# A change to a kernel

A Trainium2 kernel in raw Bass. Each change is traced through the code before it is run; then its result is given, and at the end why.

## The inputs

From the reference program:

~~~python
kernel_name = 'mk_flamingo_gated_d2_seqx_r4_119c44'
~~~

The reference program's inputs, by name, type and shape:

~~~text
x: float32 [4, 512, 256]
ctx_1024: float32 [4, 1601, 256]
g_xattn: float32 [2]
g_ffn: float32 [2]
L0_xattn_Wq_c: float32 [256, 256]
L0_xattn_bq_c: float32 [256]
L0_xattn_Wk_s: float32 [256, 256]
L0_xattn_bk_s: float32 [256]
L0_xattn_Wv_s: float32 [256, 256]
L0_xattn_bv_s: float32 [256]
L0_xattn_Wq_s: float32 [256, 256]
L0_xattn_bq_s: float32 [256]
L0_xattn_Wk_c: float32 [256, 256]
L0_xattn_bk_c: float32 [256]
L0_xattn_Wv_c: float32 [256, 256]
L0_xattn_bv_c: float32 [256]
L0_xattn_Wg: float32 [256, 512]
L0_xattn_bg: float32 [256]
L0_ffn_router_w: float32 [256, 8]
L0_ffn_up_w: float32 [8, 256, 1024]
L0_ffn_down_w: float32 [8, 1024, 256]
L1_xattn_Wq: float32 [256, 256]
L1_xattn_bq: float32 [256]
L1_xattn_Wk: float32 [256, 256]
L1_xattn_bk: float32 [256]
L1_xattn_Wv: float32 [256, 256]
L1_xattn_bv: float32 [256]
L1_xattn_Wo: float32 [256, 256]
L1_xattn_bo: float32 [256]
L1_ffn_gate_w: float32 [256, 8]
L1_ffn_gate_b: float32 [8]
L1_ffn_w1: float32 [8, 256, 1024]
L1_ffn_b1: float32 [8, 1024]
L1_ffn_w2: float32 [8, 1024, 256]
L1_ffn_b2: float32 [8, 256]
~~~

## The kernel

This version passes the check below. Parts that the changes do not touch are left out, as marked.

~~~python
from contextlib import ExitStack
import numpy as np
import concourse.bass as bass
from concourse import mybir
F32 = mybir.dt.float32
F16 = mybir.dt.float16
I32 = mybir.dt.int32
F32R = mybir.dt.float32r
ALU = mybir.AluOpType
ACT = mybir.ActivationFunctionType
AX = mybir.AxisListType
P = 128
BATCH, TOK, D = 4, 512, 256
CTX = 1601
KD = D // P
# ... lines 16 to 23 left out
E, H = 8, 1024
HT = H // P
# ... lines 26 to 28 left out
BLOCK = 256
BT = BLOCK // P
NB = BATCH * TOK // BLOCK
M = NB * BT
# ... lines 33 to 36 left out
_COLS = [
    ("bv_s", KD), ("bq_s", KD), ("bk_c", KD), ("bv_c", KD), ("bg", KD),
    ("bv1", KD), ("b1", E * HT), ("mixing", 2 * TT), ("gates", 4),
# ... lines 40 to 51 left out
class Signal:
    def __init__(self, sem):
        self.sem, self.count, self.at = sem, 0, {}
    def mark(self, name=None, by=1):
        self.count += by
        if name is not None:
            self.at[name] = self.count
        return self.sem, by
    def of(self, *name):
        return self.sem, self.at.get(name if len(name) > 1 else name[0], 0)
    def last(self):
        return self.sem, self.count
class Engine:
    def __init__(self, e):
        self.e, self.passed = e, {}
    def wait_ge(self, sem, value):
        if value > self.passed.get(sem.name, 0):
            self.e.wait_ge(sem, value)
            self.passed[sem.name] = value
class Nothing:
    def __enter__(self):
        return self
    def __exit__(self, *_):
        return False
class Count:
    def op(self, *_, **__):
        return self
    def branch(self, *_):
        return Nothing()
    def number(self, *_, **__):
        return 0
    matmul = transpose = activation = tensor_copy = tensor_tensor = tensor_scalar = scalar_tensor_tensor = op
    tensor_reduce = reciprocal = bn_stats = bn_aggr = memset = nop = then_inc = wait_ge = dma_start = op
    indirect_dma_start = reg_mov = reg_add = op
    If = Else = branch
    snap = value_load = number
class Ring:
    def __init__(self, banks):
        self.banks, self.n, self.bank, self.emptied = banks, 0, {}, {}
    def again(self):
        self.n, self.emptied = 0, {}
    def take(self, name, by, mark):
        i = self.n % len(self.banks)
        self.n += 1
        self.bank[name] = self.banks[i]
        signal, was = self.emptied.get(i, (by, None))
        self.emptied[i] = by, mark
        return self.banks[i], signal.of(was)
    def of(self, name):
        return self.bank.get(name, self.banks[0])
    def go_on(self, other):
        self.n = other.n
        self.emptied.update((i, e) for i, e in other.emptied.items() if i < min(len(self.banks), len(other.banks)))
def build(nc, t, out):
    ctx = ExitStack()
    with ctx:
        signals = []
        def signal(name):
            signals.append(Signal(ctx.enter_context(nc.semaphore(name))))
            return signals[-1]
        def sb(name, shape, dtype=F32, stack=ctx):
            return stack.enter_context(nc.sbuf_tensor(name, shape, dtype))
        def pair(name, shape, stack=ctx):
            whole = tuple(slice(None) for _ in shape)
            return sb(name + "_hi", shape, F32R, stack)[whole], sb(name + "_lo", shape, F32R, stack)[whole]
        ps = ctx.enter_context(nc.psum_tensor("banks", [P, 8, 512], F32))
        gen = Ring([ps[:, i, :] for i in (4, 5, 6)])
        mix_bank = ps[:, 7, :]
        small_in, half_in, b2_in = signal("small_in"), signal("half_in"), signal("b2_in")
        x_in = [signal(f"x_in{i}") for i in range(3)]
        rows_out = [signal(f"rows_out{i}") for i in range(2)]
        residual_out = [signal(f"residual_out{i}") for i in range(2)]
        stage_in = [signal(f"stage_in{i}") for i in range(6)]
        first_in = [signal(f"first_in{i}") for i in range(2)]
        other_in = signal("other_in")
        adding, added, other_there = signal("adding"), signal("added"), signal("other_there")
        folded, turned_x, projected, bias_row = signal("folded"), signal("turned_x"), signal("projected"), signal("bias_row")
        scored, turned_probs, mixed_up, turned_mix = (signal(n) for n in ("scored", "turned_probs", "mixed_up", "turned_mix"))
        back_scored, turned_pc, back_mixed = signal("back_scored"), signal("turned_pc"), signal("back_mixed")
        gate_in, turned_out, route_pe = signal("gate_in"), signal("turned_out"), signal("route_pe")
        turned_block, up_done, down_done = signal("turned_block"), signal("up_done"), signal("down_done")
        gates, his, row_out, exped, mix_out = (signal(n) for n in ("gates", "his", "row_out", "exped", "mix_out"))
        back_exped, gate_out, route_act = signal("back_exped"), signal("gate_out"), signal("route_act")
        hi_act, hi_dve, lo_dve, lo_pool = (signal(n) for n in ("hi_act", "hi_dve", "lo_dve", "lo_pool"))
        block_hi, activated, hidden_hi, y_out = (signal(n) for n in ("block_hi", "activated", "hidden_hi", "y_out"))
        set_up, los, normed, soft, back, combined = (signal(n) for n in ("set_up", "los", "normed", "soft", "back", "combined"))
        x_out, y_in, route_dve = signal("x_out"), signal("y_in"), signal("route_dve")
        block_lo, hidden_lo, handed = signal("block_lo"), signal("hidden_lo"), signal("handed")
        powers, base_out, zeroed = signal("powers"), signal("base_out"), signal("zeroed")
        small = sb("small", [P, NCOL])
        small_p = pair("small_pair", [P, PAIRED[1] - PAIRED[0]])
        b2 = sb("b2", [E, D])
        stage = sb("stage", [P, 3, STAGE])
        tanh_g = sb("tanh_g", [P, 4])
        half_bg = sb("half_bg", [P, KD])
        minus_half = sb("minus_half", [P, TT])
        half = sb("half_consts", [P, 3 * P + M], F16)
        before, ones, places, tiles_m = (half[:, i * P:i * P + n] for i, n in enumerate((P, P, P, M)))
        xn = sb("xn", [P, TT, ROW])[:, :, :]
        turned = pair("turned", [P, KD, TOK])
        chosen = sb("chosen", [P, NT, E], F16)
        earlier = sb("earlier", [P, NT + 1, E], F16)
        lists = sb("lists", [P, E * M])
        shared = [sb(f"onehot{i}", [P, E * P], F16) for i in range(2)]
        onehot = [s[:, :].rearrange("p (e q) -> p e q", e=E) for s in shared]
        pairwise = shared[0][:, :].bitcast(F32)
        above, same = (pairwise[:, i * TT * E * E:(i + 1) * TT * E * E].rearrange("p (t a b) -> p t a b", t=TT, a=E)
                       for i in range(2))
        logits_row = shared[1][0:E, :].bitcast(F32)
        place = sb("place", [P, TT * E])
        place3 = pairwise[:, 0:E * M]
        place_i, part_i, tile_i = (sb(f"place_i{i}", [P, TT * E], I32) for i in range(3))
        part_h, tile_h = (sb(f"place_h{i}", [P, TT, E], F16) for i in range(2))
        tokens_at = sb("tokens_at", [P, TT, E, M], F16)
        list_i = sb("list_i", [P, E * M], I32)
        counts_i = sb("counts_i", [1, E], I32)
        logits = sb("logits", [P, TT, E])
        rank = sb("rank", [P, TT, E])
        peak = sb("peak", [P, TT])
        total = sb("total", [P, TT])
        stats, moments, rstd = ({w: sb(f"norm_{w}_{n}", [P, TT, *s]) for w in ("in", "out")}
                                for n, s in (("stats", [6]), ("moments", [2]), ("rstd", [1])))
        top, sums, rinv = (sb(n, [P, TT, 2]) for n in ("top", "sums", "rinv"))
        nbias = sb("nbias", [P, TT])
        top2, nbias2, sums2 = (sb(n, [P, 2, TT]) for n in ("top2", "nbias2", "sums2"))
        rinv2 = sb("rinv2", [P, 2, TT, 2])
        key_pull = pair("key_pull", [P, KD])
        offset = sb("offset", [P, KD])
        bias_dot = sb("bias_dot", [1, 1])
        rcol = sb("rcol", [P, TT])
        class Stage:
            pass
        def operand_memory(layer):
            o, o.stack, n = Stage(), ExitStack(), f"a{layer}_"
            o.stack = ExitStack()
            o.weights = pair(n + "weights", [P, t[f"aw{layer}"].shape[1]], o.stack)
            o.ctx_c = pair(n + "ctx_cols", [P, KD, CTXP], o.stack)
            o.ctx_r = pair(n + "ctx_rows", [P, CT, D], o.stack)
            return o
        def attention_memory(layer):
            m, n = Stage(), f"a{layer}_"
            st = m.stack = ExitStack()
            m.xl = [pair(n + "xl", [P, KD, TOK], st)]
            if layer == 1:
                m.y = pair(n + "y", [P, KD, TOK], st)
            m.s0, m.s1, m.s3, m.s4 = (pair(n + f"cols{i}", [P, KD, TOK], st) for i in range(4))
            m.xl.append(m.s3 if layer else m.xl[0])
            m.g = [m.s1, m.s4 if layer else m.s1]
            m.probs = [sb(n + f"probs{i}", [P, CTXP], F32, st) for i in range(2)]
            m.pt = [pair(n + f"probs_t{i}", [P, TOK], st) for i in range(3)] + [pair(n + "probs_t_tail", [P, P], st)]
            m.mixed = [sb(n + f"mixed{i}", [P, D], F32, st) for i in range(2)]
            m.work = sb(n + "work", [P, KD, TOK], F32, st)
            if layer == 0:
                m.pc = sb(n + "pc", [P, TT, TOK], F32, st)
            m.x = [sb(n + f"x{i}", [P, TT, D], F32, st) for i in range(3 if layer else 2)]
            m.rrow = m.work[0:1, 0, :]
            return m
        def expert_memory(layer):
            m, n = Stage(), f"m{layer}_"
            st = m.stack = ExitStack()
            m.ups = [pair(n + f"up{i}", [P, KD, H], st) for i in range(2)]
            m.downs = [pair(n + f"down{i}", [P, HT, D], st) for i in range(2)]
            m.first, m.other = (sb(n + w, [P, BT, ROW], F32, st)[:, :, :] for w in ("first_block", "other_block"))
            m.xt_first = [(turned[0][:, :, c], turned[1][:, :, c]) for c in (slice(0, BLOCK), slice(BLOCK, 2 * BLOCK))]
            m.xt_other = [pair(n + f"xt{i}", [P, KD, BLOCK], st) for i in range(2)]
            m.act = [sb(n + f"act_out{i}", [P, BLOCK], F32, st)[:, :] for i in range(3)]
            m.hidden = [pair(n + f"hidden{f}", [P, BLOCK], st) for f in range(HT)]
            m.y = sb(n + "y", [P, BT, D], F32, st)[:, :, :]
            m.w_first, m.w_last = ([sb(n + f"{w}{i}", [P, BT], F32, st)[:, :] for i in range(2)] for w in ("w_first", "w_last"))
            m.w_other = [sb(n + f"w_other{i}", [P, BT], F32, st)[:, :] for i in range(3)]
            m.i_last = [sb(n + f"i_last{i}", [P, BT], I32, st)[:, :] for i in range(2)]
            m.stage = [sb(n + f"stage{i}", [P, STAGE], F32, st)[:, :] for i in range(3 if layer else 1)]
# ... lines 224 to 249 left out
        def wt(layer, i, k, a=0, n=P):
# ... lines 251 to 258 left out
        slots_m = [Ring(list(enumerate([*own_stage, *exp[i].stage]))) for i in range(2)]
        staged = {}
        def source(piece):
# ... lines 262 to 272 left out
            layer, x, quarter = n
            if quarter < KD:
                return t[f"up{layer}"][x].rearrange("(k p) f -> p k f", p=P)[:, quarter, :], H
            a = (quarter - KD) * HT // 2
            return t[f"down{layer}"][x].rearrange("(f p) d -> p f d", p=P)[:, a:a + HT // 2, :], HT // 2 * D
        def target(piece):
# ... lines 279 to 289 left out
            else:
                layer, x, quarter = n
                if quarter < KD:
                    to, cut = exp[layer].ups[x % 2], (slice(None), quarter, slice(None))
                else:
                    a = (quarter - KD) * HT // 2
                    to, cut = exp[layer].downs[x % 2], (slice(None), slice(a, a + HT // 2), slice(None))
# ... lines 297 to 313 left out
        def fetch(q, piece, ring):
            src, n = source(piece)
            (i, slot), emptied = ring.take(piece, low(piece), piece)
            staged[piece] = i, slot[:, 0:n]
            q.wait_ge(*emptied)
            q.e.dma_start(slot[:, 0:n], src).then_inc(*stage_in[i].mark(piece, 16))
# ... lines 320 to 340 left out
        def convert(q, engine, pieces):
            for piece in pieces:
                if who(piece)[0] == engine:
                    high_part(q, piece)
                if who(piece)[1] == engine:
                    low_part(q, piece)
# ... lines 347 to 464 left out
        def tensor_fold(q, layer):
# ... lines 466 to 468 left out
            if layer:
                q.wait_ge(*y_out.of(0, E * NB - 1))
# ... lines 471 to 1130 left out
        def vector_finish_lists(q, layer):
# ... lines 1132 to 1135 left out
            spare = col("spare").unsqueeze(1).to_broadcast([P, E * NB, BT])
# ... lines 1137 to 1146 left out
        def sync_attention_0(q):
# ... lines 1148 to 1150 left out
            for piece in [("w", 0, 0), *first[0:4], ("w", 0, WKC // 2)]:
                fetch(q, piece, slots)
            for b in range(BATCH):
                if b == 0:
                    for piece in first[4:8]:
                        fetch(q, piece, slots)
                    sync_constants(q)
                    fetch(q, ("w", 0, WV // 2), slots)
                fetch(q, ("pick", b, 0), slots)
                if b == 0:
                    fetch(q, ("w", 0, WG // 2), slots)
# ... lines 1162 to 1166 left out
                fetch(q, ("pick", b, 1), slots)
                if b + 1 < BATCH:
                    for piece in context(0, b + 1):
                        fetch(q, piece, slots)
# ... lines 1171 to 1275 left out
        def vector_attention_0(q):
# ... lines 1277 to 1288 left out
            for b in range(BATCH):
                more = b + 1 < BATCH
                for i in range(TT + 2):
# ... lines 1292 to 1325 left out
                    elif i == 4:
# ... lines 1327 to 1330 left out
                        if more:
                            vector_measure(q, "in", 0, b + 1)
                    elif i == 5:
# ... lines 1334 to 1339 left out
                        if more:
# ... lines 1341 to 1343 left out
                pieces = context(0, b + 1) if more else []
                targets_free(q, b + 1)
                for which in range(2):
                    if which:
                        vector_back_queries(q, b, 1)
                        convert(q, "d", pieces[2:3])
                        if more:
# ... lines 1351 to 1369 left out
                if more:
                    vector_queries(q, 0, b + 1)
                vector_turn_out(q, b)
                if more:
                    vector_bias_column(q, 0, b + 1)
                vector_measure(q, "out", 0, b)
        def gpsimd_attention_0(q):
# ... lines 1377 to 1380 left out
            for b in range(BATCH):
                more = b + 1 < BATCH
# ... lines 1383 to 1385 left out
                if more:
                    gpsimd_power(q, "in", 0, b + 1)
                convert(q, "p", [("pick", b, 1)])
                pieces = context(0, b + 1) if more else []
# ... lines 1390 to 1393 left out
        def sync_attention_1(q):
            sync_x(q, 1, 0)
            for b in range(BATCH):
                if b:
                    for piece in context(1, b)[6:8]:
                        fetch(q, piece, slots)
# ... lines 1400 to 1404 left out
                if b + 1 < BATCH:
                    for piece in context(1, b + 1)[0:6]:
                        fetch(q, piece, slots)
        def tensor_attention_1(q):
# ... lines 1409 to 1413 left out
            for b in range(BATCH):
                more = b + 1 < BATCH
                for i in range(TT + 2):
# ... lines 1417 to 1431 left out
                    elif more and i == 5:
# ... lines 1433 to 1440 left out
                    elif more and i == 4:
                        tensor_turn_x(q, "xl", 1, b + 1)
                if more:
# ... lines 1444 to 1447 left out
                if more:
# ... lines 1449 to 1454 left out
        def scalar_attention_1(q):
# ... lines 1456 to 1459 left out
            for b in range(BATCH):
                more = b + 1 < BATCH
                pieces = context(1, b + 1) if more else []
                for i in range(TT + 2):
# ... lines 1464 to 1474 left out
                    elif more and i == 4:
                        q.wait_ge(*scored.of(1, b, TT - 1))
                        convert(q, "a", pieces[0:1])
                    elif more and i == 5:
# ... lines 1479 to 1487 left out
                    elif more and i == 4:
                        scalar_turn_x(q, "xl", 1, b + 1)
                if more:
# ... lines 1491 to 1496 left out
        def vector_attention_1(q):
# ... lines 1498 to 1503 left out
            for b in range(BATCH):
                more = b + 1 < BATCH
                for i in range(TT + 2):
# ... lines 1507 to 1523 left out
                    elif i == 4:
# ... lines 1525 to 1528 left out
                        if more:
                            vector_measure(q, "in", 1, b + 1)
                            vector_apply(q, "in", 1, b + 1)
                    elif more and i == 5:
# ... lines 1533 to 1537 left out
                    elif more and i == 4:
# ... lines 1539 to 1544 left out
                    vector_put(q, 1, b - 1, 3)
                if more:
                    vector_bias_column(q, 1, b + 1)
                vector_sum(q, b)
            vector_output(q, BATCH - 1)
            vector_measure(q, "out", 1, BATCH - 1)
        def gpsimd_attention_1(q):
            gpsimd_power(q, "in", 1, 0)
            for b in range(BATCH):
                pieces = context(1, b + 1) if b + 1 < BATCH else []
                if b:
                    convert(q, "p", context(1, b)[6:8])
                    gpsimd_power(q, "out", 1, b - 1)
                if pieces:
                    gpsimd_power(q, "in", 1, b + 1)
                    convert(q, "p", pieces[0:6])
            gpsimd_power(q, "out", 1, BATCH - 1)
        prefetched = [("w", 1, 0), ("w", 1, 1), *context(1, 0)]
        def ahead(layer, e):
            return prefetched[2 * e:2 * e + 2] if layer == 0 and 0 <= e < E - 1 else []
        def quarter(layer, e, n):
            return "ex", layer, e, n
        def numbered(e, j):
            return e * NB + j
        def core_over(layer):
            return x_out.of(layer, BATCH - 1, "all")
        def landed(layer, e, j):
            return other_there.of(layer, e, j) if j else first_in[e % 2].of(layer, e, j)
        def block_rows(layer, e, j):
            return exp[layer].other if j else exp[layer].first
        def block_xt(layer, e, j):
            return exp[layer].xt_other[j % 2] if j else exp[layer].xt_first[e % 2]
        def x_bank(j):
            return ps[:, 5, :] if j else ps[:, 7, :]
        def in_place(e, j):
            return numbered(e, j - 1) if j > 1 else numbered(e - 1, NB - 1) if j else numbered(e - 1, 0)
        def in_columns(e, j):
            return numbered(e, j - 2) if j > 2 else numbered(e - 1, NB - 1) if j else numbered(e - 2, 0)
        def weights_of_before(m, e, j):
            return m.w_other[(j - 1) % 3] if j > 1 else m.w_first[e % 2] if j else m.w_last[(e - 1) % 2]
        def counts(q, layer):
            q.wait_ge(*route_dve.of("count", layer))
            return [q.e.snap(q.e.value_load(counts_i[0:1, e:e + 1], min_val=0, max_val=BATCH * TOK)) for e in range(E)]
        def catch_up(q, own, before_):
            for s, n in zip(own, before_):
                if s.count > n:
                    if n:
                        q.e.wait_ge(s.sem, n)
                    q.e.nop().then_inc(s.sem, s.count - n)
        def blocks(q, layer, held, own, e, j, block):
            if j == NB:
                return
            before_, passed = [s.count for s in own], dict(q.passed)
            with q.e.If(held[e] > BLOCK * j):
                block(q, layer, e, j)
                blocks(q, layer, held, own, e, j + 1, block)
            with q.e.Else():
                catch_up(q, own, before_)
            q.passed = passed
        up_ring = Ring([ps[:, i, 0:BLOCK] for i in range(5)])
        y_bank = ps[:, 6, :]
        def tensor_down(q, layer, n, e, f):
            m = exp[layer]
            d, (h_hi, h_lo) = m.downs[e % 2], m.hidden[f]
            q.wait_ge(*ready(quarter(layer, e, KD + f // 4)))
            q.wait_ge(*hidden_lo.of(layer, n, f))
            q.wait_ge(*y_out.of(layer, n - 1))
            for i in range(BT):
                c = slice(i * P, (i + 1) * P)
                mm = three(q, y_bank[:, i * D:(i + 1) * D], (h_hi[:, c], h_lo[:, c]), (d[0][:, f, :], d[1][:, f, :]),
                           f == 0 and i == 0, f == HT - 1)
            mm.then_inc(*down_done.mark((layer, n, f)))
        def tensor_turn_block(q, layer, e, j):
            g = block_rows(layer, e, j)
            q.wait_ge(*landed(layer, e, j))
            q.wait_ge(*block_lo.of(layer, in_place(e, j)))
            for i in range(BT):
                for k in range(KD):
                    c = k * BLOCK + i * P
                    mm = q.e.transpose(x_bank(j)[:, c:c + P], g[:, i, k * P:(k + 1) * P], ident)
# ... lines 1625 to 1634 stand in the diff
                fs = slice(f * P, (f + 1) * P)
                for k in range(KD):
                    q.wait_ge(*ready(quarter(layer, e, k)))
                q.wait_ge(*block_lo.of(layer, n))
                q.wait_ge(*emptied)
# ... lines 1640 to 1650 stand in the diff
            tensor_turn_x(q, "r", layer, b)
            tensor_find(q, layer, b)
            tensor_choose(q, layer, b)
            tensor_place(q, layer, b)
            if layer:
                tensor_turn_weights(q, b)
                tensor_add_biases(q, b)
            for i in range(TT):
                tensor_put(q, layer, b, i)
            tensor_count(q, layer)
            held = counts(q, layer)
            q.wait_ge(*route_dve.of("listed", layer))
            tensor_turn_block(q, layer, 0, 0)
            for e in range(E):
                tensor_block(q, layer, e, 0)
                blocks(q, layer, held, own, e, 1, tensor_block)
            for f in range(HT):
                tensor_down(q, layer, E * NB - 1, E - 1, f)
        gelu = (ACT.Gelu_apprx_tanh, ACT.Gelu)
        def earlier_use(n, f, uses):
            return divmod(n * HT + f - uses, HT)
        def scalar_turn_block(q, layer, e, j):
            n = numbered(e, j)
            q.wait_ge(*turned_block.of(layer, n))
            q.wait_ge(*up_done.of(layer, in_columns(e, j), HT - 1))
            q.e.activation(block_xt(layer, e, j)[0], x_bank(j).rearrange("p (k t) -> p k t", k=KD), ACT.Copy).then_inc(
                *block_hi.mark((layer, n)))
        def scalar_y(q, layer, n, w):
            m = exp[layer]
            q.wait_ge(*down_done.of(layer, n, HT - 1))
            q.wait_ge(*handed.of("w", layer, n))
            q.wait_ge(*added.of(layer, n - 1))
            for i in range(BT):
                q.e.activation(m.y[:, i, :], y_bank[:, i * D:(i + 1) * D], ACT.Copy, scale=w[:, i:i + 1]).then_inc(
# ... lines 1685 to 1690 stand in the diff
                q.wait_ge(*hidden_lo.of(layer, *earlier_use(n, f, 3)))
                src = up_ring.of((layer, n, f))
                if layer == 0:
                    q.e.activation(a, src, gelu[0]).then_inc(*activated.mark((layer, n, f)))
                else:
                    q.e.activation(a, src, gelu[1], bias=col("b1", e * HT + f)).then_inc(*activated.mark((layer, n, f)))
# ... lines 1697 to 1707 stand in the diff
            q.wait_ge(*core_over(layer))
            convert(q, "a", [quarter(layer, 0, 0)])
            convert(q, "a", [quarter(layer, 0, 1)])
            scalar_turn_x(q, "r", layer, b)
            convert(q, "a", [quarter(layer, 0, 2)])
            scalar_find(q, layer, b)
            convert(q, "a", [quarter(layer, 0, 3)])
            scalar_choose(q, layer, b)
            if layer:
                scalar_turn_weights(q, b)
            held = counts(q, layer)
            scalar_turn_block(q, layer, 0, 0)
            for e in range(E):
                scalar_block(q, layer, e, 0)
                blocks(q, layer, held, own, e, 1, scalar_block)
            scalar_y(q, layer, E * NB - 1, exp[layer].w_last[(E - 1) % 2])
        def vector_turn_block(q, layer, e, j):
            m, n = exp[layer], numbered(e, j)
            q.wait_ge(*landed(layer, e, j))
            q.wait_ge(*y_out.of(layer, numbered(e, j - 3) if j > 3 else numbered(e - 1, NB - 2) if j else numbered(e - 2, NB - 1)))
            w = m.w_other[j % 3] if j else m.w_first[e % 2]
            q.e.tensor_copy(w, block_rows(layer, e, j)[:, :, D + e]).then_inc(*handed.mark(("w", layer, n)))
            hi, lo = block_xt(layer, e, j)
            q.wait_ge(*block_hi.of(layer, n))
            q.e.tensor_tensor(lo, x_bank(j).rearrange("p (k t) -> p k t", k=KD), f32(hi), ALU.subtract).then_inc(
                *block_lo.mark((layer, n)))
        def vector_keep_last(q, layer, e, j):
            m, n, o = exp[layer], numbered(e, j), e * M + j * BT
            if j == 0:
                q.wait_ge(*y_out.of(layer, numbered(e - 2, NB - 1)))
                q.wait_ge(*added.of(layer, n - 2))
            q.wait_ge(*handed.last())
            q.e.tensor_copy(m.w_last[e % 2], m.w_other[j % 3] if j else m.w_first[e % 2]).then_inc(*handed.mark(("w_last", layer, n)))
            q.e.tensor_copy(m.i_last[e % 2], list_i[:, o:o + BT]).then_inc(*handed.mark(("last", layer, n)))
# ... lines 1742 to 1765 stand in the diff
            vector_turn_x(q, "r", layer, b)
            vector_choose(q, layer, b)
            vector_weigh(q, layer, b)
            vector_place(q, layer, b)
            vector_mark(q, layer, b, 0)
            if layer:
                vector_add_biases(q, b)
            vector_put(q, layer, b, 0)
            vector_mark(q, layer, b, 1)
            vector_put(q, layer, b, 1)
            vector_mark(q, layer, b, 2)
            vector_mark(q, layer, b, 3)
            vector_put(q, layer, b, 2)
            vector_put(q, layer, b, 3)
            vector_finish_lists(q, layer)
            held = counts(q, layer)
            q.wait_ge(*rows_out[layer].of(layer, b))
            q.wait_ge(*residual_out[layer].of(layer, b))
            q.e.tensor_scalar(exp[layer].i_last[1], col("spare"), -1.0, None, ALU.add).then_inc(*handed.mark(("last", layer, -2)))
            vector_turn_block(q, layer, 0, 0)
            for e in range(E):
                vector_block(q, layer, e, 0)
                blocks(q, layer, held, own, e, 1, vector_block)
        others_begun, adds_begun = [0], [0]
        def gpsimd_gather(q, layer, e, j):
            g, there = block_rows(layer, e, j), other_in if j else first_in[e % 2]
            q.wait_ge(*turned_block.of(layer, in_place(e, j)))
            q.wait_ge(*handed.of("w", layer, in_place(e, j)))
            for i in range(BT):
                o = e * M + j * BT + i
                q.e.indirect_dma_start(out=g[:, i, :], out_offset=None, in_=rows_d[layer],
                                       in_offset=bass.IndirectOffsetOnAxis(ap=list_i[:, o:o + 1], axis=0)).then_inc(
                    *there.mark((layer, e, j), 16))
            if j:
                q.e.reg_add(others_begun[0], others_begun[0], 16 * BT)
        def gpsimd_there(q, layer, e, j):
            q.e.wait_ge(other_in.sem, q.e.snap(others_begun[0]))
            q.e.nop().then_inc(*other_there.mark((layer, e, j)))
        def gpsimd_add(q, layer, e, j):
            m, n = exp[layer], numbered(e, j)
            q.wait_ge(*y_out.of(layer, n - 1))
            if j == 0:
                q.wait_ge(*handed.of("last", layer, n - 1))
            for i in range(BT):
                o = e * M + (j - 1) * BT + i
                at = list_i[:, o:o + 1] if j else m.i_last[(e - 1) % 2][:, i:i + 1]
                q.e.indirect_dma_start(out=acc_d[layer], out_offset=bass.IndirectOffsetOnAxis(ap=at, axis=0),
                                       in_=m.y[:, i, :], in_offset=None, compute_op=ALU.add).then_inc(*adding.mark(None, 16))
            q.e.reg_add(adds_begun[0], adds_begun[0], 16 * BT)
        def gpsimd_added(q, layer, n):
            q.e.wait_ge(adding.sem, q.e.snap(adds_begun[0]))
# ... lines 1817 to 1824 stand in the diff
                gpsimd_there(q, layer, e, j + 1)
# ... lines 1826 to 1837 stand in the diff
            q.wait_ge(*route_dve.of("listed", layer))
            for there in (rows_out[layer], residual_out[layer]):
                q.wait_ge(*there.of(layer, BATCH - 1))
            gpsimd_gather(q, layer, 0, 0)
            q.e.memset(m.y, 0.0).then_inc(*zeroed.mark(("y", layer)))
            q.wait_ge(*zeroed.of("y", layer))
            q.wait_ge(*handed.of("last", layer, -2))
            for i in range(BT):
                q.e.indirect_dma_start(out=acc_d[layer], out_offset=bass.IndirectOffsetOnAxis(ap=m.i_last[1][:, i:i + 1], axis=0),
                                       in_=m.y[:, i, :], in_offset=None, compute_op=ALU.add).then_inc(*adding.mark(None, 16))
            q.e.reg_add(adds_begun[0], adds_begun[0], 16 * BT)
            held = counts(q, layer)
            for e in range(E):
                gpsimd_block(q, layer, e, 0)
                blocks(q, layer, held, own, e, 1, gpsimd_block)
            gpsimd_added(q, layer, E * NB - 2)
            gpsimd_add(q, layer, E, 0)
            gpsimd_added(q, layer, "all")
        def sync_experts(q, layer):
            b = BATCH - 1
            for x in range(4):
                fetch(q, quarter(layer, 0, x), slots)
            sync_rows(q, layer, b)
            sync_residual(q, layer, b)
            q.wait_ge(*rows_out[layer].of(layer, b))
            q.wait_ge(*residual_out[layer].of(layer, b))
            slots_m[layer].go_on(slots)
            for e in range(E):
                if e + 1 < E:
                    for x in range(4):
                        fetch(q, quarter(layer, e + 1, x), slots_m[layer])
                for piece in ahead(layer, e):
                    fetch(q, piece, slots_m[layer])
            slots.go_on(slots_m[layer])
        def sync_program(q):
            sync_attention_0(q)
            sync_experts(q, 0)
            sync_attention_1(q)
            sync_experts(q, 1)
            q.wait_ge(*residual_out[0].last())
            q.wait_ge(*residual_out[1].last())
            q.wait_ge(*added.of(1, "all"))
        def tensor_program(q):
            tensor_attention_0(q)
            tensor_experts(q, 0)
            tensor_attention_1(q)
            tensor_experts(q, 1)
        def scalar_program(q):
            scalar_attention_0(q)
            scalar_experts(q, 0)
            scalar_attention_1(q)
            scalar_experts(q, 1)
        def vector_program(q):
            vector_attention_0(q)
            vector_experts(q, 0)
            vector_attention_1(q)
            vector_experts(q, 1)
        def gpsimd_program(q):
            for r in (*others_begun, *adds_begun):
                q.e.reg_mov(r, 0)
            gpsimd_attention_0(q)
            gpsimd_experts(q, 0)
            gpsimd_attention_1(q)
            gpsimd_experts(q, 1)
        for program in (sync_program, tensor_program, scalar_program, vector_program, gpsimd_program):
            program(Engine(Count()))
        for s in signals:
            s.count = 0
        for r in (gen, up_ring, slots, *slots_m):
            r.again()
        block = ctx.enter_context(nc.Block())
        @block.sync
        def _(e):
            sync_program(Engine(e))
        @block.tensor
        def _(e):
            tensor_program(Engine(e))
        @block.scalar
        def _(e):
            scalar_program(Engine(e))
        @block.vector
        def _(e):
            vector_program(Engine(e))
        @block.gpsimd
        def _(e):
            others_begun[:] = [e.alloc_register("others_begun")]
            adds_begun[:] = [e.alloc_register("adds_begun")]
            gpsimd_program(Engine(e))
def columns(w):
    a, b = w.shape
    return w.reshape(a // P, P, b).transpose(1, 0, 2).reshape(P, -1)
def kernel(**inputs):
    import concourse.bacc as _bacc
    from concourse.bass_utils import run_bass_kernel_spmd as _run
    g = {k: np.asarray(v) for k, v in inputs.items()}
    a = {}
    a["x"] = g["x"].reshape(BATCH * TOK, D)
    ctx = g["ctx_1024"]
    padded = np.concatenate([ctx, np.repeat(ctx[:, -1:], CTXP - CTX, axis=1)], axis=1)
    a["ctx_cols"] = padded.transpose(0, 2, 1).reshape(BATCH, KD, P, CTXP).transpose(0, 2, 1, 3)
    rows = np.concatenate([ctx, np.repeat(ctx[:, -1:], CT * P - CTX, axis=1)], axis=1)
    a["ctx_rows"] = rows.reshape(BATCH, CT, P, D).transpose(0, 2, 1, 3)
    one = np.float32(1)
    pos = (np.arange(TOK, dtype=np.float32) + np.float32(0.5)) * np.float32(CTX / TOK) - np.float32(0.5)
    pos = np.clip(pos, np.float32(0), np.float32(CTX - 1))
    lo = np.floor(pos).astype(np.int32)
    hi = np.minimum(lo + 1, CTX - 1)
    share = pos - lo.astype(np.float32)
    picked = np.stack([ctx[:, lo], ctx[:, hi]], axis=1)
    a["ctx_picked"] = picked.transpose(0, 1, 3, 2).reshape(BATCH, 2, KD, P, TOK).transpose(0, 1, 3, 2, 4).reshape(
        BATCH, 2, P, KD * TOK)
    L0, L1 = "L0_xattn_", "L1_xattn_"
    a["aw0"] = np.concatenate([columns(w) for w in (
        g[L0 + "Wq_c"], g[L0 + "Wk_s"], g[L0 + "Wv_s"].T, g[L0 + "Wq_s"].T, g[L0 + "Wk_c"].T, g[L0 + "Wv_c"].T,
        g[L0 + "Wg"].T)], axis=1)
# ... lines 1953 to 1985 left out
~~~

## The check

Each version is built for the chip and then run in the instruction-level simulator with its race detector on. The run must end, and the outputs must be finite and agree with the reference within bounds. A version can fail by a data race, a semaphore race, a deadlock, NaN or inf, wrong values, a read of memory that it has not written, or a refusal by the build. The simulator fills memory that was never written with NaN and refuses most reads of bytes that still belong to an earlier tile.

## Change 1, to the kernel above

~~~diff
--- before.py
+++ after.py
@@ -1625,10 +1625,9 @@
             mm.then_inc(*turned_block.mark((layer, numbered(e, j))))
         def tensor_block(q, layer, e, j):
             m, n, xt = exp[layer], numbered(e, j), block_xt(layer, e, j)
-            last_e = e if j else e - 1
             if n:
-                for f in range(3):
-                    tensor_down(q, layer, n - 1, last_e, f)
+                for f in range(HT):
+                    tensor_down(q, layer, n - 1, e if j else e - 1, f)
             u = m.ups[e % 2]
             for f in range(HT):
                 bank, emptied = up_ring.take((layer, n, f), activated, (layer, n, f))
@@ -1640,11 +1639,9 @@
                 for k in range(KD):
                     mm = three(q, bank, (u[0][:, k, fs], u[1][:, k, fs]), (xt[0][:, k, :], xt[1][:, k, :]), k == 0, k == KD - 1)
                 mm.then_inc(*up_done.mark((layer, n, f)))
-                if n and f + 3 < HT:
-                    tensor_down(q, layer, n - 1, last_e, f + 3)
-                if f == 3 and j + 1 < NB:
+                if f == 1 and j + 1 < NB:
                     tensor_turn_block(q, layer, e, j + 1)
-                if f == 5 and j == 0 and e + 1 < E:
+                if f == 4 and j == 0 and e + 1 < E:
                     tensor_turn_block(q, layer, e + 1, 0)
         def tensor_experts(q, layer):
             b, own = BATCH - 1, [turned_block, up_done, down_done]
@@ -1685,6 +1682,8 @@
                     *y_out.mark((layer, n)))
         def scalar_block(q, layer, e, j):
             m, n = exp[layer], numbered(e, j)
+            if n:
+                scalar_y(q, layer, n - 1, weights_of_before(m, e, j))
             for f in range(HT):
                 a = m.act[(n * HT + f) % 3]
                 q.wait_ge(*up_done.of(layer, n, f))
@@ -1697,11 +1696,9 @@
                 q.wait_ge(*activated.last())
                 q.wait_ge(*down_done.of(layer, n - 1, f))
                 q.e.activation(m.hidden[f][0], a, ACT.Copy).then_inc(*hidden_hi.mark((layer, n, f)))
-                if f == 3 and j + 1 < NB:
+                if f == 1 and j + 1 < NB:
                     scalar_turn_block(q, layer, e, j + 1)
-                if n and f == 4:
-                    scalar_y(q, layer, n - 1, weights_of_before(m, e, j))
-                if f == 5 and j == 0 and e + 1 < E:
+                if f == 4 and j == 0 and e + 1 < E:
                     scalar_turn_block(q, layer, e + 1, 0)
         def scalar_experts(q, layer):
             b, own = BATCH - 1, [block_hi, activated, hidden_hi, y_out]
@@ -1742,24 +1739,24 @@
         def vector_block(q, layer, e, j):
             m, n = exp[layer], numbered(e, j)
             more = j == 0 and e + 1 < E
+            if more:
+                q.wait_ge(*up_done.of(layer, n - 1, HT - 1))
+                convert(q, "d", [quarter(layer, e + 1, x) for x in range(KD)])
             for f in range(HT):
                 hi, lo = m.hidden[f]
                 q.wait_ge(*hidden_hi.of(layer, n, f))
                 q.e.tensor_tensor(lo, m.act[(n * HT + f) % 3], f32(hi), ALU.subtract).then_inc(*hidden_lo.mark((layer, n, f)))
-                if more and f < KD:
-                    q.wait_ge(*up_done.of(layer, n - 1, HT - 1))
-                    convert(q, "d", [quarter(layer, e + 1, f)])
-                if j == 0 and f in (2, 4):
-                    convert(q, "d", ahead(layer, e - 1)[f // 2 - 1:f // 2])
-                if f == 3 and j + 1 < NB:
+                if f == 1 and j + 1 < NB:
                     vector_turn_block(q, layer, e, j + 1)
-                if f == 5:
+                if f == 3:
                     vector_keep_last(q, layer, e, j)
-                if f == 5 and more:
+                if f == 4 and more:
                     vector_turn_block(q, layer, e + 1, 0)
-                if more and f >= 6:
+                if more and f in (2, 5):
                     q.wait_ge(*down_done.of(layer, n - 1, HT - 1))
-                    convert(q, "d", [quarter(layer, e + 1, f - 4)])
+                    convert(q, "d", [quarter(layer, e + 1, KD + f // 3)])
+                if j == 0 and f >= 6:
+                    convert(q, "d", ahead(layer, e - 1)[f - 6:f - 5])
         def vector_experts(q, layer):
             b, own = BATCH - 1, [block_lo, hidden_lo, handed]
             vector_apply(q, "out", layer, b)
@@ -1817,8 +1814,8 @@
             q.e.nop().then_inc(*added.mark((layer, n)))
         def gpsimd_block(q, layer, e, j):
             n, more = numbered(e, j), j == 0 and e + 1 < E
-            if j + 1 < NB:
-                gpsimd_gather(q, layer, e, j + 1)
+            if j == 0:
+                gpsimd_gather(q, layer, e, 1)
             if more:
                 gpsimd_gather(q, layer, e + 1, 0)
             if j + 1 < NB:
@@ -1826,12 +1823,14 @@
             gpsimd_added(q, layer, n - 2)
             if more:
                 convert(q, "p", [quarter(layer, e + 1, x) for x in range(KD)])
+            if n:
+                gpsimd_add(q, layer, e, j)
+            if j + 2 < NB:
+                gpsimd_gather(q, layer, e, j + 2)
+            if more:
+                convert(q, "p", [quarter(layer, e + 1, x) for x in range(KD, 4)])
             if j == 0:
                 convert(q, "p", ahead(layer, e - 1))
-            if n:
-                gpsimd_add(q, layer, e, j)
-            if more:
-                convert(q, "p", [quarter(layer, e + 1, x) for x in range(KD, 4)])
         def gpsimd_experts(q, layer):
             own, m = [other_there, added], exp[layer]
             convert(q, "p", [quarter(layer, 0, x) for x in range(4)])
~~~

### Trace

1. Hunks in order.
 - `tensor_block`: all eight `tensor_down` of block n-1 now precede the ups. The block turns move from f=3 and f=5 to f=1 and f=4. Touches `y_bank` (bank 6), `up_ring` (banks 0-4), `x_bank` (5 and 7), `down_done`, `turned_block`.
 - `scalar_block`: `scalar_y` moves from f==4 to the start; turns at f=1 and f=4. Touches `m.y`, `y_out`, `block_hi`.
 - `vector_block`: quarters 0 and 1 of expert e+1 convert before the loop, quarters 2 and 3 at f=2 and f=5, `ahead(layer, e - 1)` at f=6 and 7. `vector_keep_last` moves to f=3.
 - `gpsimd_block`: the gather of j+1 becomes gather 1 at j==0 plus a gather of j+2 after the add. Quarters 2 and 3 now convert before `ahead`. Touches `exp.other`, `other_in`, the stage slots.
 - Constants: NB = 2048/256 = 8, BT = 2, HT = 8, KD = 2, E = 8.

2. Tensor order. Down(n-1,f) waits `hidden_lo.of(layer, n, f)` with n set to n-1. Vector finishes that in block n-1, before it enters block n. It also waits y_out(n-2), made by `scalar_y(n-2)` at the start of scalar's block n-1. Scalar's hidden write for (n,f) waits down_done(n-1,f), already issued. `up_ring` has five banks: up f=5 waits activated f=0, which follows `scalar_y(n-1)`, which needs down_done(n-1,7), issued earlier. That closes without a cycle.

3. `scalar_y(n-1)` waits `added.of(layer, n - 1)` with the argument shifted, that is added(n-2). Pool gives that in block n by `gpsimd_added(q, layer, n - 2)`, after `gpsimd_there`. For j=0 the awaited gather 1 needs turned_block(e-1,7), supplied by the previous expert's block or `catch_up`. No wait there depends on scalar's block n, so y is reached. `w_last` for j=0 comes from `vector_keep_last` in an earlier block.

4. Block turns at f=1. `tensor_turn_block(e,j+1)` waits landed(e,j+1), given by `gpsimd_there` early in Pool's block, and block_lo(in_place), for example numbered(e,1) when j+1=2. Bank 5 is thus read before it is rewritten. At j=0, f=4 uses bank 7 after block_lo(numbered(e,0)). These close.

5. Pool's gather of j+2 in block j waits turned_block and the "w" handover of numbered(e,j+1), both produced at f=1 of block j. Later block j+1 does `gpsimd_there(e,j+2)` with the register total. Question: what if block j+1 does not run, because `held[e] > BLOCK * (j+1)` is false? The gather of j+2 is in flight and no `gpsimd_there` follows it in that expert. `catch_up` raises only `other_there` and `added`. Next, block (e+1,0) issues `gpsimd_gather(q, layer, e, 1)` into the same `exp.other`, waiting on turned_block and handed only. Two gathers into the same SBUF bytes then lack a completion wait. The Trainium skill, in its DMA page, says that two DMAs through one engine are not ordered and that only the completion semaphore orders them. It occurs for any expert whose last block has j ≤ 5. This is a suspect for B. Before the change each gather was followed in its own block by `gpsimd_there`.

6. Stage slots. `slots_m = Ring(own_stage + exp[i].stage)`. The tensor `stage` is `[P, 3, STAGE]`, and layer 0 has `range(3 if layer else 1)`, one more; the six `stage_in` signals match 3+3 in layer 1. The line defining `own_stage` is left out, but those printed sizes give 4 slots in layer 0.

7. Fetch order on sync, layer 0: q(1)0..3, ahead(0)0..1, q(2)0..3, ahead(1)0..1. With a ring of 4 and a relative start of 0: q(1) takes slots 0,1,2,3; ahead(0) takes 0,1; q(2)0,1 take 2,3; q(2)2 takes slot 0 and q(2)3 slot 1. `fetch` does `q.wait_ge(*emptied)`, the signal `low(piece)` of the slot's former piece. So q(2)2 is not loaded until the low part of ahead(0)[0] is made.

8. Who makes that? Block (1,0) converts `ahead(layer, e - 1)` = ahead(0), on Vector with "d" and on Pool with "p"; `scalar_block` as shown has no such convert. On Vector the new order is q(2)0, q(2)1, then at f=2 `convert(q, "d", [quarter(layer, e + 1, KD + f // 3)])` = q(2)2, at f=5 q(2)3, and only at f=6 ahead(0)[0]. On Pool it is q(2)0..1, add, gather, q(2)2..3, and then `convert(q, "p", ahead(layer, e - 1))`.

9. Does either engine get past q(2)2? Its conversion must read a staged piece that waits on slot 0, and slot 0 waits on ahead(0)[0], queued behind q(2)2 on both engines. If Vector makes high parts and Pool low parts, Vector stops at f=2 and Pool at q(2)2, while sync stops in `fetch` of q(2)2. The previous order had ahead at f=2 and 4 before q2 and q3 at f≥6, and on Pool before the adds. `who` and `low` are left out; only a split placing quarter 2 wholly on one engine and ahead wholly on the other would escape.

10. Middle and last trips. For e=0, `ahead(0, -1)` is empty, and q(1) needs four slots of a handed-over ring, so it proceeds. The cycle first shows at e=1, block (1,0). Layer 1 has no `ahead` pieces and six slots, so it would not stall this way. Downs targets: q2 and q3 still follow `down_done.of(layer, n - 1, HT - 1)` on Vector and `gpsimd_add`'s y_out wait on Pool.

11. Weighing. The unwaited gather of step 5 depends on token counts and on how the race detector treats two gathers on one queue. The slot cycle of steps 7-9 holds on every schedule and needs no data condition, only the ring of four and the usual split of conversion. The forecast is a hang in layer 0 at expert 1, with the unwaited gather as the alternative.

Verdict before the run: it deadlocks (chance of passing: 4 in 100).

### Result

The version failed with a data race.

~~~text
RaceCondition: Single-core race (core 0)
WRITE(m0_other_block) without proper synchronization with prior op WRITE(m0_other_block) that updates other_in to 176, but this WRITE only waited on other_in >= 160. Both are SDMA packets (numbered per (queue, engine) ring, over the whole run, in the order their producers registered them): prior is packets on SWDGE queue 0 (qPoolDynamic) engines 0,1,2,3,4,5,6,7,8,9,10,11,12,13,14,15 (#24 on engine 0); current is packets on SWDGE queue 0 (qPoolDynamic) engines 0,1,2,3,4,5,6,7,8,9,10,11,12,13,14,15 (#26 on engine 0): same ring (engine 0), but no packet from #24 up to (not including) #26 carries  [cut]
Prior Instruction I-37513 :  PL DMACopy out=[dt.float32@m0_other_block_set:[[528, 128], [1, 264]]] in=[dt.float32@rows0_set:[[264, 2304], [1, 264]], dt.int32@list_i_set+12:[[128, 128], [1, 1]], R[Pool_last_index_37511]] queue=qPoolDynamic mode=Copy oob_is_err=True cce_op=AluOpType.bypass single_packet=False ant_dge_precooked=False  update:S[other_in]+=16
Current Instruction I-37621 :  PL DMACopy out=[dt.float32@m0_other_block_set:[[528, 128], [1, 264]]] in=[dt.float32@rows0_set:[[264, 2304], [1, 264]], dt.int32@list_i_set+18:[[128, 128], [1, 1]], R[Pool_last_index_37619]] queue=qPoolDynamic mode=Copy oob_is_err=True cce_op=AluOpType.bypass single_packet=False ant_dge_precooked=False  update:S[other_in]+=16
~~~

## Trying a fix

Step 5 found it: prior, list column 12, is gather (0,6), raising other_in to 176; current, column 18, is gather (1,1), having waited only for 160. Each gather belongs beside its `gpsimd_there`. Steps 7 to 9 likely name a second fault, so `ahead` again precedes quarter 2.

~~~diff
--- before.py
+++ after.py
@@ -1753,9 +1753,9 @@
                 if f == 4 and more:
                     vector_turn_block(q, layer, e + 1, 0)
+                if j == 0 and f == 2:
+                    convert(q, "d", ahead(layer, e - 1))
                 if more and f in (2, 5):
                     q.wait_ge(*down_done.of(layer, n - 1, HT - 1))
                     convert(q, "d", [quarter(layer, e + 1, KD + f // 3)])
-                if j == 0 and f >= 6:
-                    convert(q, "d", ahead(layer, e - 1)[f - 6:f - 5])
         def vector_experts(q, layer):
             b, own = BATCH - 1, [block_lo, hidden_lo, handed]
@@ -1815,6 +1815,6 @@
         def gpsimd_block(q, layer, e, j):
             n, more = numbered(e, j), j == 0 and e + 1 < E
-            if j == 0:
-                gpsimd_gather(q, layer, e, 1)
+            if j + 1 < NB:
+                gpsimd_gather(q, layer, e, j + 1)
             if more:
                 gpsimd_gather(q, layer, e + 1, 0)
@@ -1826,10 +1826,8 @@
             if n:
                 gpsimd_add(q, layer, e, j)
-            if j + 2 < NB:
-                gpsimd_gather(q, layer, e, j + 2)
+            if j == 0:
+                convert(q, "p", ahead(layer, e - 1))
             if more:
                 convert(q, "p", [quarter(layer, e + 1, x) for x in range(KD, 4)])
-            if j == 0:
-                convert(q, "p", ahead(layer, e - 1))
         def gpsimd_experts(q, layer):
             own, m = [other_there, added], exp[layer]
~~~

Every gather into `m.other` is again followed by `gpsimd_there` in the same block, so a skipped block leaves none in flight, at the end of the layer either. Vector and Pool both convert quarters 0 and 1, then `ahead`, then quarters 2 and 3, which four slots can feed. The moved downs, `scalar_y` and block turns stay. The remaining risk is a left-out wait or conversion split that the new order upsets. Chance of passing: 86 in 100.

The patched version passed the check.

The run confirms that the race is gone; the patched version was not run on a chip. The patch cures the fault: block j's gather is followed there by `gpsimd_there`. It gives up the gather of `j + 2` one block ahead. Waiting for `other_in` to reach `others_begun[0]` before gather 1 and at the layer's end should keep it. Moving `ahead`, and the forecast's "four slots can feed", rest on the left-out `own_stage`, `who` and `low`; no run tested that hunk alone.

## Why change 1 failed

The deciding rule is in the Trainium skill's DMA page: a write of a later DMA is not ordered after a write of an earlier one, even on one ring, and the order that a kernel author has is a wait for the full completion semaphore. The kernel before the change gathered `j + 1` and waited for it in the same block, so a block that did not run left nothing in flight. On a chip the older rows could land last, so harm is possible there too (not run).

The trace in hindsight. Step 5 found this race exactly. Step 11 went wrong: it set the race behind the hang because it "depends on token counts and on how the race detector treats two gathers on one queue". The DMA rule quoted in step 5 already answered the second doubt. On the first, any expert but the last with at most 1536 tokens leaves a gather unwaited before the next expert's; the last expert can leave one unwaited at the layer's end.

Order was also left unchecked. In block (1,0) Pool's gather stands at the top of `gpsimd_block`, ahead of every convert, while the claimed stall starts only at the conversion of quarter 2. The race is therefore met first.

The slot cycle of steps 7 to 9 is likely, but no run showed it: its four slots fit the printed sizes, while the split by `who` and `low` is not shown. The patched version also restored the order of `ahead` before quarter 2, so its pass does not tell whether the changed order would have stalled.

To carry over. When a prefetch is moved one conditional block further ahead, check the branch in which the consuming block does not run: its completion wait is skipped, and whatever next writes or reads those bytes must be ordered after the prefetch's completion. When two faults are found, compare where each stands in the instruction stream before ranking them.
